# A change to a kernel

A Trainium2 kernel in raw Bass. Each change is traced through the code before it is run; then its result is given, and at the end why.

## The inputs

The reference program's inputs, by name, type and shape:

~~~text
dense_ctx: float32 [1024, 16]
ids: int32 [1024, 39]
tbl_0: float32 [1250, 16]
tbl_1: float32 [12500, 16]
tbl_2: float32 [125000, 16]
tbl_3: float32 [1000, 16]
tbl_4: float32 [125000, 16]
tbl_5: float32 [1250, 16]
tbl_6: float32 [125000, 16]
tbl_7: float32 [1250, 16]
tbl_8: float32 [125000, 16]
tbl_9: float32 [1000, 16]
tbl_10: float32 [125000, 16]
tbl_11: float32 [1250, 16]
tbl_12: float32 [125000, 16]
tbl_13: float32 [125000, 16]
tbl_14: float32 [1250, 16]
tbl_15: float32 [1250, 16]
tbl_16: float32 [125000, 16]
tbl_17: float32 [1000, 16]
tbl_18: float32 [125000, 16]
tbl_19: float32 [1000, 16]
tbl_20: float32 [12500, 16]
tbl_21: float32 [1000, 16]
tbl_22: float32 [1000, 16]
tbl_23: float32 [125000, 16]
tbl_24: float32 [1250, 16]
tbl_25: float32 [125000, 16]
tbl_26: float32 [125000, 16]
tbl_27: float32 [12500, 16]
tbl_28: float32 [1250, 16]
tbl_29: float32 [1000, 16]
tbl_30: float32 [1250, 16]
tbl_31: float32 [125000, 16]
tbl_32: float32 [125000, 16]
tbl_33: float32 [1250, 16]
tbl_34: float32 [1250, 16]
tbl_35: float32 [1000, 16]
tbl_36: float32 [12500, 16]
tbl_37: float32 [12500, 16]
tbl_38: float32 [1250, 16]
W_top1: float32 [208, 512]
b_top1: float32 [512]
W_top2: float32 [512, 256]
b_top2: float32 [256]
W_top3: float32 [256, 1]
L0_rec_W0: float32 [1521, 128]
L0_rec_W1: float32 [2496, 128]
~~~

## The kernel

This version passes the check below. Parts that the changes do not touch are left out, as marked.

~~~python
from contextlib import ExitStack
import numpy as np
import concourse.bass as bass
from concourse import mybir
ALU = mybir.AluOpType
ACT = mybir.ActivationFunctionType
AX = mybir.AxisListType
F32 = mybir.dt.float32
F32R = mybir.dt.float32r
BF16 = mybir.dt.bfloat16
I32 = mybir.dt.int32
P = 128
BATCH, FIELDS, DIM, MAPS = 1024, 39, 16, 128
NEXT = MAPS // 2
DENSE, TOP1, TOP2 = 16, 512, 256
BLOCKS = BATCH // P
QUARTERS = 4
TILES = BLOCKS * QUARTERS
DT = DIM // QUARTERS
BANK = 512
COLS = DT * P
PAIR = 2
WIDE = PAIR * COLS
SHIFTS = FIELDS // 2 + 1
# ... lines 25 to 65 stand in the diff
        if kind in TOWER and at < 0:
            kind = "-"
        layer = layer_of(kind)
        n = done.get((layer, at), 0)
        done[layer, at] = n + 1
        events.append((kind, at, PAIR * n))
# ... lines 72 to 88 stand in the diff
    for s in range(SHIFTS):
        for f in range(FIELDS):
            g = (f + s) % FIELDS
            a[s % REP * FIELDS + f, s // REP] = f * FIELDS + g
            if s:
# ... lines 94 to 107 stand in the diff
        for f in range(FIELDS):
            for g in {f, (f + s) % FIELDS}:
                fold[s % REP * FIELDS + f, s // REP, g] = -1 if s else 2
    return fold
def build(nc, ids, tables, sel_in, fold_in, w0a_in, w0b_in, w1_in, dense_in, top1_in, b1_in, top2_in, b2_in,
          top3_in, eye_in, out):
# ... lines 114 to 128 stand in the diff
        for kind, _, _ in events:
# ... lines 130 to 136 stand in the diff
    for e, (kind, tile, c) in enumerate(events):
# ... lines 138 to 151 stand in the diff
        n = upto[name][e] - back
        return None if n < 1 else upto[name].index(n)
    with ExitStack() as ctx:
        def sb(name, shape, dt=F32):
            return ctx.enter_context(nc.sbuf_tensor(name, shape, dt))
        def sem(name):
# ... lines 158 to 177 stand in the diff
        warm = sb("warm", [P, 1])
        feat_c = sb("feat_c", [P, P])
        feat_d = sb("feat_d", [P, P])
        act1 = sb("act1", [P, TOP1 // P, P])
        act2 = sb("act2", [P, TOP2 // P, P])
        top1 = sb("top1", [P, 2, TOP1])
        top2 = sb("top2", [P, TOP1 // P, TOP2])
        top3 = sb("top3", [P, TOP2 // P])
# ... lines 186 to 209 stand in the diff
        w_ready = sem("w_ready")
        sel_ready = sem("sel_ready")
        filled = sem("filled")
        copied = sem("copied")
        squared = sem("squared")
        multiplied = sem("multiplied")
# ... lines 216 to 222 stand in the diff
        direct_feats = sem("direct_feats")
        cur_feats = sem("cur_feats")
        top1_act = sem("top1_act")
        top2_act = sem("top2_act")
        y_ready = sem("y_ready")
        stored = sem("stored")
# ... lines 229 to 235 stand in the diff
                    slots_of(e, i)
# ... lines 237 to 250 stand in the diff
            return (e - head) // per_block, (e - head) % per_block
        @block.sync
# ... lines 253 to 275 stand in the diff
            def load_dense(b, i):
                src = dense_in[b] if isinstance(i, int) else dense_in[bass.ds(b + i, 1)].rearrange("a d n -> (a d) n")
# ... lines 278 to 300 stand in the diff
            sp.dma_start(b1[:], b1_in).then_inc(top_loaded, 16)
# ... lines 302 to 309 stand in the diff
            sp.dma_start(out, y_row[:, P:]).then_inc(stored, 16)
# ... lines 311 to 410 stand in the diff
                    dve.wait_ge(filled, through("fills", first["M", b - 1], i))
                dve.tensor_reduce(feat[lo:P, :], maps[lo:P, which].rearrange("p q (d b) -> p b (q d)", d=DT),
# ... lines 413 to 424 stand in the diff
                    if last["0", QUARTERS * c + QUARTERS - 1] + SUM_LAG == e:
                        sum_dims(0, feat_d, NEXT, c, i, direct_ready, direct_feats)
# ... lines 427 to 438 stand in the diff
            dve.wait_ge(sel_loaded, 32)
            dve.tensor_copy(sel[:].rearrange("p s m -> p (s m)"), stage_sel)
            dve.tensor_copy(eye[:], eye_f[:]).then_inc(sel_ready, 1)
# ... lines 442 to 488 stand in the diff
            def copy_y(e, b, i):
                at = (b + 1) * P + i * P
                to = y_row[:, at:at + P] if isinstance(i, int) else y_row[:, bass.ds(at, P)]
                act.copy(to, slot_of(e)[0:1, 1, 0:P]).then_inc(y_ready, 1)
            def tower(e, i):
                kind, b, _ = events[e]
                act.wait_ge(filled, through("fills", e, i))
                if kind == "M":
                    for m in range(TOP1 // P):
                        ins = act.activation(act1[:, m, :], slot_of(e)[:, 0, m * P:(m + 1) * P], ACT.Relu,
                                             bias=b1[:, m:m + 1])
                    ins.then_inc(top1_act, 1)
                    copy_y(e, b - 1, i)
                if kind == "N":
                    for m in range(TOP2 // P):
                        ins = act.activation(act2[:, m, :], slot_of(e)[:, 0, m * P:(m + 1) * P], ACT.Relu,
                                             bias=b2[:, m:m + 1])
                    ins.then_inc(top2_act, 1)
# ... lines 507 to 524 stand in the diff
            act.wait_ge(w_ready, 1)
            act.wait_ge(top_loaded, 5 * 16)
            timeline(act, slots_of)
        @block.tensor
        def _(pe):
            def third_layer(e, b, i):
                pe.wait_ge(top2_act, b + 2 + i)
                for q in range(TOP2 // P):
                    ins = pe.matmul(slot_of(e)[0:1, 1, 0:P], top3[:, q:q + 1], act2[:, q, :],
                                    start=(q == 0), stop=(q == TOP2 // P - 1))
                return ins
            def fill(e, i):
                kind, tile, c = events[e]
                was = user_before(e, "slots", SLOTS)
                if was is not None:
                    of, b = events[was][:2]
                    if of == "T":
# ... lines 542 to 555 stand in the diff
                    return
                if kind == "M":
                    third_layer(e, tile - 1, i)
                    pe.wait_ge(dense_loaded, 16 * (tile + 1) + i * 16)
                    pe.wait_ge(direct_feats, tile + 1 + i)
                    pe.wait_ge(cur_feats, tile + 1 + i)
                    for m in range(TOP1 // P):
                        for q, f in enumerate((feat_c, feat_d)):
                            ins = pe.matmul(to[:, 0, m * P:(m + 1) * P], top1[:, q, m * P:(m + 1) * P], f[:],
                                            start=(q == 0), stop=(q == 1))
                    ins.then_inc(filled, 1)
                    return
                if kind == "N":
                    pe.wait_ge(top1_act, tile + 1 + i)
                    for m in range(TOP2 // P):
                        for q in range(TOP1 // P):
                            ins = pe.matmul(to[:, 0, m * P:(m + 1) * P], top2[:, q, m * P:(m + 1) * P], act1[:, q, :],
                                            start=(q == 0), stop=(q == TOP1 // P - 1))
                    ins.then_inc(filled, 1)
                    return
                if kind == "T":
                    pe.wait_ge(split, 4 * (tile // QUARTERS) + 4 + i * 4)
                    flat = to[0:KR, 0, :].bitcast(BF16)
                    for d in range(DT):
# ... lines 580 to 636 stand in the diff
def kernel(**inputs):
    import concourse.bacc as bacc
    from concourse.bass_utils import run_bass_kernel_spmd
    nc = bacc.Bacc("TRN2", target_bir_lowering=False, num_devices=1)
    arrays = {}
    def given(name, a):
        a = np.ascontiguousarray(a)
        arrays[name] = a
        return nc.dram_tensor(name, a.shape, mybir.dt.from_np(a.dtype), kind="ExternalInput").ap()
    def rows_of(w, index):
        w = np.concatenate([w, np.zeros((1, w.shape[1]), w.dtype)])
        return w[index].reshape(index.shape[0], -1)
# ... lines 649 to 655 stand in the diff
    top1[:, 0] = t1[NEXT:NEXT + MAPS]
    top1[NEXT:, 1] = t1[0:NEXT]
    top1[0:DENSE, 1] = t1[NEXT + MAPS:]
# ... lines 659 to 665 stand in the diff
        given("w1_dram", rows_of(w1, w1_at)),
        given("dense_dram", np.asarray(inputs["dense_ctx"]).reshape(BLOCKS, P, DENSE).transpose(0, 2, 1)),
        given("top1_dram", top1),
        given("b1_dram", np.asarray(inputs["b_top1"]).reshape(-1, P).T),
        given("top2_dram", np.asarray(inputs["W_top2"]).reshape(-1, P, TOP2).transpose(1, 0, 2)),
        given("b2_dram", np.asarray(inputs["b_top2"]).reshape(-1, P).T),
        given("top3_dram", np.asarray(inputs["W_top3"]).reshape(-1, P).T),
        given("eye_dram", np.eye(P, dtype=np.float32)),
        nc.dram_tensor("y_dram", (1, BATCH), F32, kind="ExternalOutput").ap(),
# ... lines 675 to 677 left out
    return r.results[0]["y_dram"].reshape(BATCH, 1)
~~~

## The check

Each version is built for the chip and then run in the instruction-level simulator with its race detector on. The run must end, and the outputs must be finite and agree with the reference within bounds. A version can fail by a data race, a semaphore race, a deadlock, NaN or inf, wrong values, a read of memory that it has not written, or a refusal by the build. The simulator fills memory that was never written with NaN and refuses most reads of bytes that still belong to an earlier tile. The race detector takes semaphore waits and drains, with what follows from them, as order. Queue order serves between TensorE's matmuls and transposes, except in the row-tile case below; on another engine it does not order a compute instruction's write after an earlier compute instruction's read, whatever the distance. It also counts as data races, when nothing orders them, two engines on one PSUM bank and 32-partition quadrant, reads included; two matmuls from different row tiles of one tiling mode into one bank and quadrant; and two Pool instructions in which different Q7 cores both read or both write the same 16 partitions, the cores being counted from each operand's start partition. A wait on an engine's compute instruction covers its earlier compute instructions. Most reads of SBUF or PSUM bytes last written under another tensor's name are refused, padding included.

## Change 1, to the kernel above

~~~diff
--- before.py
+++ after.py
@@ -25,41 +25,47 @@
 REP = 3
 ROWS0 = REP * FIELDS
 CH0 = -(-SHIFTS // REP)
+PARTS = 3
+KR = PARTS * FIELDS
 CH1 = -(-FIELDS // 2)
-PARTS = 3
-SELS = CH0 + CH1
-STEPS0 = -(-CH0 // PAIR)
-BLOCK_EVENTS = ("1D01T0110110D11", "1D01101M011T0D11", "1DN0110110110D1T", "1D0110110110D1T")
-FIRST_EVENTS = ("1D1011010101D1T", "PDM0110101110D1T")
-LAST_EVENTS = ("1D0P1011011T0D1", "1D01101M1011T0D1", "1D01N1011011T0D1", "1101101101DT0D1",
-               "1D0P10110110TD1", "1D01101M10110TD1", "1D01NP01P01PT0D1", "1D0P10PP01PT0D1")
-AHEAD = {"1": 0, "P": 0, "D": 0, "0": 2, "Z": 2, "T": 3}
-LAYER0, LAYER1, TOWER = "0Z", "1PD", "MNY"
+FPAD = 2 * CH1
+TILE_EVENTS = "FF0F0F0F0FTFFFF"
+FIRST_EVENTS = "FFZFZFZFZFTFFFF"
+TOWER_AT = {1: (12, "M"), 2: (7, "N")}
+AHEAD = {"F": 0, "S": 0, "V": 0, "0": 1, "Z": 1, "T": 2}
+LAYER0, LAYER1, SPLITS, TOWER = "0Z", "FSV", "0ZSV", "MNY"
+HEAD_EVENTS = [("T", 0), ("T", 1)] + [("Z", 0)] * 4 + [("-", None)] * 3
+TAIL_EVENTS = [("-", None)] * 6 + [(k, BLOCKS - 1) for k in TOWER]
 RING = 4
-LOOK = 3
-PE_LOW_LAG = 1
-HEAD_EVENTS = [("T", 0), ("T", 1)] + [("Z", 0)] * STEPS0 + [("Z", 1)] * STEPS0 + [("T", 2)]
-TAIL_EVENTS = [("-", None)] * 6 + [(k, BLOCKS - 1) for k in TOWER]
-SLOTS = 3
-NBUF = 7
+XRING = 2
+SLOTS = 2
+NSPLIT = 4
 NSQ = 4
-NKEPT = 4
-STORE_LAG = 2
-LEAD = 5
+NPROD = 8
+FILL_LEAD = 3
+MULT_LEAD = 3
+ACT_LEAD = 2
+LOW_LEAD = 1
 LOW_LAG = 1
-RELU_LAG = 3
-HEAD_RELU_LAG = 1
+SPREAD_LEAD = 5
+STORE_LAG = 0
+RELU_LAG = 2
 SUM_LAG = RELU_LAG + 2
-GATHER_FIRST = 21
-FIRST_TABLES = 28
-GATHER_REST = 15
-SPLIT_AT = 18
-MOST = 36
+SPLIT_AT = 28
+GATHER_AT = 33
 def layer_of(kind):
     return "1" if kind in LAYER1 else "0" if kind in LAYER0 else kind
+def block_events():
+    tiles = []
+    for q in range(QUARTERS):
+        kinds = list(TILE_EVENTS)
+        if q in TOWER_AT:
+            at, kind = TOWER_AT[q]
+            kinds.insert(at, kind)
+        tiles.append("".join(kinds))
+    return tiles
 def plan():
     events, done = [], {}
-    tiles = FIRST_EVENTS + BLOCK_EVENTS[len(FIRST_EVENTS):] + BLOCK_EVENTS * (BLOCKS - 3) + LAST_EVENTS
     def add(kind, at):
         if kind in AHEAD and at >= TILES:
             return
@@ -72,17 +78,15 @@
     for kind, tile in HEAD_EVENTS:
         add(kind, tile)
     for t in range(TILES):
-        for kind in tiles[t]:
-            add(kind, t // QUARTERS - 1 if kind in TOWER else t + AHEAD[kind])
+        kinds = FIRST_EVENTS if t == 0 else block_events()[t % QUARTERS]
+        for kind in kinds:
+            if kind == "M" and t // QUARTERS > 0:
+                add("M", t // QUARTERS - 1)
+            else:
+                add(kind, t // QUARTERS - 1 if kind in TOWER else t + AHEAD[kind])
     for kind, b in TAIL_EVENTS:
         add(kind, b)
     return events
-def spread_steps():
-    found = set()
-    for kinds in FIRST_EVENTS + BLOCK_EVENTS + LAST_EVENTS:
-        steps = [k for k in kinds if k in LAYER1]
-        found |= {n for n, k in enumerate(steps) if k == "D"}
-    return sorted(found)
 def pairs():
     a = -np.ones((ROWS0, CH0), np.int64)
     b = -np.ones((ROWS0, CH0), np.int64)
@@ -94,14 +98,12 @@
                 b[s % REP * FIELDS + f, s // REP] = g * FIELDS + f
     return a, b
 def selections():
-    sel = np.zeros((PARTS, FIELDS, SELS, P), np.float32)
+    sel = np.zeros((PARTS, FIELDS, CH0, ROWS0), np.float32)
     for s in range(SHIFTS):
         for f in range(FIELDS):
             for g in (f, (f + s) % FIELDS):
                 sel[:, g, s // REP, s % REP * FIELDS + f] = 1
-    for f in range(FIELDS):
-        sel[:, f, CH0 + f // 2, f % 2 * NEXT:f % 2 * NEXT + NEXT] = 1
-    return sel.reshape(PARTS * FIELDS, SELS, P)
+    return sel.reshape(KR, CH0, ROWS0)
 def own_squares():
     fold = np.zeros((ROWS0, CH0, FIELDS), np.float32)
     for s in range(SHIFTS):
@@ -114,15 +116,11 @@
     events = plan()
     n_ev = len(events)
     head = len(HEAD_EVENTS)
-    per_block = sum(map(len, BLOCK_EVENTS))
+    per_block = sum(map(len, block_events()))
     block_at = [head + per_block * b for b in range(BLOCKS)]
-    KR = PARTS * FIELDS
-    SPREAD = spread_steps()
-    FIELDS_STEP = 2 * PAIR
-    NF = FIELDS_STEP * len(SPREAD)
-    assert all(step * FIELDS_STEP >= MOST or (step + 1) * FIELDS_STEP <= MOST for step in SPREAD)
-    counted = {"fills": "T1P" + LAYER0 + TOWER, "slots": "T1P" + LAYER0 + TOWER, "steps": LAYER0 + LAYER1,
-               "copies": "T", "steps0": LAYER0, "steps1": LAYER1, "kept": "PD", "low_v": "1Z", "low_p": "0PD"}
+    split_chunks = [c for c in range(0, CH1, PAIR) if any(k in "SV" and at == c for k, _, at in events)]
+    counted = {"fills": "T" + LAYER0 + TOWER, "slots": "T" + LAYER0 + TOWER, "copies": "T", "steps0": LAYER0,
+               "splits": SPLITS, "steps1": LAYER1, "native": "F", "rounds": "SV", "low_v": "ZV", "low_p": "0S"}
     upto = {}
     for name, kinds in counted.items():
         n, upto[name] = 0, []
@@ -130,7 +128,8 @@
             n += kind in kinds
             upto[name].append(n)
     a_block = {name: to[block_at[2]] - to[block_at[1]] for name, to in upto.items()}
-    assert not (a_block["slots"] % SLOTS or a_block["steps"] % NBUF or a_block["steps0"] % NSQ or a_block["kept"] % NKEPT)
+    assert not (a_block["slots"] % SLOTS or a_block["splits"] % NSPLIT or a_block["steps0"] % NSQ
+                or a_block["steps1"] % NPROD)
     def through(name, e, i):
         return upto[name][e] + i * a_block[name]
     first, last = {}, {}
@@ -138,14 +137,16 @@
         layer = layer_of(kind)
         first.setdefault((layer, tile), e)
         last[layer, tile] = e
-    first_spread = min(e for e, event in enumerate(events) if event[0] == "D")
-    last_spread = {tile: e for e, (kind, tile, _) in enumerate(events) if kind == "D"}
-    def buf(e):
-        return (upto["steps"][e] - 1) % NBUF
+    def opens(e):
+        return first[layer_of(events[e][0]), events[e][1]] == e
+    def closes(e):
+        return last[layer_of(events[e][0]), events[e][1]] == e
+    def prod(e):
+        return (upto["steps1"][e] - 1) % NPROD
+    def half(e):
+        return (upto["splits"][e] - 1) % NSPLIT
     def sq(e):
         return (upto["steps0"][e] - 1) % NSQ
-    def kept(e):
-        return (upto["kept"][e] - 1) % NKEPT
     def slot_of(e):
         return slot[(upto["slots"][e] - 1) % SLOTS]
     def user_before(e, name, back):
@@ -158,20 +159,22 @@
             return ctx.enter_context(nc.semaphore(name))
         ids_now = sb("ids_now", [P, FIELDS], I32)
         rows = sb("rows", [P, FIELDS * DIM])
-        rows_kept = sb("rows_kept", [P, DIM, NF])
-        xrows = sb("xrows", [NF, RING, COLS])
+        rows_kept = sb("rows_kept", [P, DIM, FPAD])
+        xrows = sb("xrows", [FPAD, XRING, COLS])
         rest = sb("rest", [P, DIM, FIELDS])
         parts = sb("parts", [P, DIM, PARTS, FIELDS], BF16)
         xparts = sb("xparts", [KR, RING, COLS], BF16)
-        hid = sb("hid", [P, RING, COLS])
         maps = sb("maps", [P, 2, QUARTERS, COLS])
         squares = sb("squares", [P, NSQ, WIDE])
-        products = sb("products", [P, NKEPT, WIDE])
-        zh = sb("zh", [P, NBUF, WIDE], F32R)
-        zl = sb("zl", [P, NBUF, WIDE], F32R)
-        wh = sb("wh", [P, SELS, MAPS], F32R)
-        wl = sb("wl", [P, SELS, MAPS], F32R)
-        sel = sb("sel", [KR, SELS, P], BF16)
+        products = sb("products", [P, NPROD, WIDE])
+        zh = sb("zh", [P, NSPLIT, WIDE], F32R)
+        zl = sb("zl", [P, NSPLIT, WIDE], F32R)
+        w0h = sb("w0h", [ROWS0, CH0, MAPS], F32R)
+        w0l = sb("w0l", [ROWS0, CH0, MAPS], F32R)
+        w1 = sb("w1", [P, CH1, MAPS])
+        w1h = sb("w1h", [P, CH1, MAPS], F32R)
+        w1l = sb("w1l", [P, CH1, MAPS], F32R)
+        sel = sb("sel", [KR, CH0, ROWS0], BF16)
         fold = sb("fold", [ROWS0, CH0, FIELDS])
         eye = sb("eye", [P, P], BF16)
         eye_f = sb("eye_f", [P, P])
@@ -186,24 +189,23 @@
         b1 = sb("b1", [P, TOP1 // P])
         b2 = sb("b2", [P, TOP2 // P])
         y_row = sb("y_row", [1, P + BATCH])
-        x_dram = nc.dram_tensor("x_dram", (RING, 2, NF // 2, COLS), F32, kind="Internal").ap()
-        stage_sel = maps[:].rearrange("p a q c -> p (a q c)")[0:KR, 0:SELS * P]
-        stage_w1 = squares[:].rearrange("p a c -> p (a c)")[:, 0:CH1 * MAPS]
-        stage_w0a = squares[:].rearrange("p a c -> p (a c)")[0:ROWS0, CH1 * MAPS:SELS * MAPS]
+        x_dram = nc.dram_tensor("x_dram", (RING, 2, CH1, COLS), F32, kind="Internal").ap()
+        stage_sel = maps[:].rearrange("p a q c -> p (a q c)")[0:KR, 0:CH0 * ROWS0]
+        stage_w0a = squares[:].rearrange("p a c -> p (a c)")[0:ROWS0, 0:CH0 * MAPS]
         stage_w0b = products[:, 0, 0:CH0 * MAPS][0:ROWS0]
         psum = ctx.enter_context(nc.psum_tensor("psum", [P, 8, BANK], F32))
         slot = [psum[:, PAIR * s:PAIR * s + PAIR, :] for s in range(SLOTS)]
-        acc = [psum[:, SLOTS * PAIR + s, :] for s in range(2)]
+        acc = [psum[:, 4 + s, :] for s in range(2)]
+        hid = psum[:, 6:8, :]
         ids_loaded = sem("ids_loaded")
-        w_loaded = sem("w_loaded")
+        w0_loaded = sem("w0_loaded")
+        w1_loaded = sem("w1_loaded")
         sel_loaded = sem("sel_loaded")
         top_loaded = sem("top_loaded")
-        gathered_most = sem("gathered_most")
         gathered = sem("gathered")
-        split_most = sem("split_most")
         split = sem("split")
         setup_v = sem("setup_v")
-        spread = [sem(f"spread{n}") for n in range(NKEPT)]
+        spread = [sem(f"spread{n}") for n in range(NPROD)]
         x_stored = [sem(f"x_stored{n}") for n in range(RING)]
         dense_loaded = sem("dense_loaded")
         folded = sem("folded")
@@ -216,7 +218,8 @@
         rounded = sem("rounded")
         low_v = sem("low_v")
         low_p = sem("low_p")
-        summed = sem("summed")
+        split_done = sem("split_done")
+        native_done = sem("native_done")
         hid_ready = sem("hid_ready")
         direct_ready = sem("direct_ready")
         cur_ready = sem("cur_ready")
@@ -229,7 +232,7 @@
         block = ctx.enter_context(nc.Block())
         loop_from, loop_to = 1, BLOCKS - 2
         def timeline(engine, slots_of):
-            for e in range(-max(LOOK, LEAD), block_at[loop_from]):
+            for e in range(-max(FILL_LEAD, SPREAD_LEAD), block_at[loop_from]):
                 slots_of(e, 0)
             with engine.Fori(0, loop_to - loop_from) as i:
                 for e in range(block_at[loop_from], block_at[loop_from + 1]):
@@ -237,14 +240,15 @@
             for e in range(block_at[loop_to], n_ev + SUM_LAG):
                 slots_of(e, 0)
         def wait_low(engine, e, i):
-            if events[e][0] in "1Z":
+            if events[e][0] in "ZV":
                 engine.wait_ge(low_v, through("low_v", e, i))
             else:
                 engine.wait_ge(low_p, through("low_p", e, i))
-        def spreads(e):
-            return sum(events[x][0] == "D" and kept(x) == kept(e) for x in range(e + 1))
-        def rows_in(b):
-            return 16 * (FIELDS * (b + 1) - MOST)
+        def wait_read(engine, e, i):
+            if events[e][0] == "F":
+                engine.wait_ge(native_done, through("native", e, i))
+            else:
+                wait_low(engine, e, i)
         def kind_of(e):
             return events[e][0] if 0 <= e < n_ev else None
         def place_of(e):
@@ -253,23 +257,22 @@
         def _(sp):
             def spread_x(e, i):
                 _, tile, c = events[e]
-                was = user_before(e, "kept", NKEPT)
+                was = user_before(e, "steps1", NPROD)
                 if was is not None:
-                    wait_low(sp, was, i)
-                if e == first_spread:
+                    wait_read(sp, was, i)
+                if opens(e) and tile == 0:
                     sp.wait_ge(x_stored[0], 16)
-                row = FIELDS_STEP * SPREAD.index(c // PAIR)
-                for half in range(2):
-                    if half and e == last_spread[tile] and tile + 1 < TILES:
+                for h in range(2):
+                    if h and closes(e) and tile + 1 < TILES:
                         sp.wait_ge(x_stored[(tile + 1) % RING], 16 * ((tile + 1) // RING + 1) + i * 16)
-                    src = x_dram[tile % RING, half, row // 2:row // 2 + PAIR, :]
-                    sp.dma_start(products[half * NEXT:half * NEXT + NEXT, kept(e), :].rearrange("p (n c) -> p n c", n=PAIR),
-                                 src.partition_broadcast(NEXT)).then_inc(spread[kept(e)], 16)
+                    src = x_dram[tile % RING, h, c:c + PAIR, :]
+                    sp.dma_start(products[h * NEXT:h * NEXT + NEXT, prod(e), :].rearrange("p (n c) -> p n c", n=PAIR),
+                                 src.partition_broadcast(NEXT)).then_inc(spread[prod(e)], 16)
             def store_x(e, i):
                 tile = events[e][1]
                 sp.wait_ge(copied, through("copies", e, i))
                 sp.dma_start(x_dram[tile % RING].rearrange("h n c -> (h n) c"),
-                             xrows[:, tile % RING, :]).then_inc(x_stored[tile % RING], 16)
+                             xrows[:, tile % XRING, :]).then_inc(x_stored[tile % RING], 16)
             def load_ids(b, i):
                 src = ids[b] if isinstance(i, int) else ids[bass.ds(b + i, 1)].rearrange("a p f -> (a p) f")
                 sp.dma_start(ids_now[:], src).then_inc(ids_loaded, 16)
@@ -278,23 +281,23 @@
                 sp.dma_start(feat_d[0:DENSE, :], src).then_inc(dense_loaded, 16)
             def slots_of(e, i):
                 b, at = place_of(e)
-                if kind_of(e + LEAD) == "D":
-                    spread_x(e + LEAD, i)
                 if kind_of(e - STORE_LAG) == "T":
                     store_x(e - STORE_LAG, i)
-                if e >= head and at == GATHER_FIRST - 3 and b + 2 < BLOCKS:
-                    sp.wait_ge(gathered, rows_in(b + 1) + i * (16 * FIELDS))
+                if kind_of(e + SPREAD_LEAD) in tuple(LAYER1):
+                    spread_x(e + SPREAD_LEAD, i)
+                if e >= head and at == GATHER_AT - 3 and b + 2 < BLOCKS:
+                    sp.wait_ge(gathered, 16 * FIELDS * (b + 2) + i * (16 * FIELDS))
                     load_ids(b + 2, i)
                 if kind_of(e - 1) == "M" and events[e - 1][1] + 1 < BLOCKS:
                     sp.wait_ge(filled, through("fills", e - 1, i))
                     load_dense(events[e - 1][1] + 1, i)
             load_ids(0, 0)
-            sp.dma_start(stage_w0a, w0a_in).then_inc(w_loaded, 16)
-            sp.dma_start(stage_w0b, w0b_in).then_inc(w_loaded, 16)
-            sp.dma_start(fold[:], fold_in).then_inc(w_loaded, 16)
-            sp.dma_start(stage_w1, w1_in).then_inc(w_loaded, 16)
+            sp.dma_start(stage_w0a, w0a_in).then_inc(w0_loaded, 16)
+            sp.dma_start(stage_w0b, w0b_in).then_inc(w0_loaded, 16)
+            sp.dma_start(fold[:], fold_in).then_inc(w0_loaded, 16)
             sp.dma_start(stage_sel, sel_in).then_inc(sel_loaded, 16)
             sp.dma_start(eye_f[:], eye_in).then_inc(sel_loaded, 16)
+            sp.dma_start(w1[:].rearrange("p c m -> p (c m)"), w1_in).then_inc(w1_loaded, 16)
             sp.dma_start(top1[:], top1_in).then_inc(top_loaded, 16)
             sp.dma_start(top2[:], top2_in).then_inc(top_loaded, 16)
             sp.dma_start(top3[:], top3_in).then_inc(top_loaded, 16)
@@ -302,8 +305,7 @@
             sp.dma_start(b2[:], b2_in).then_inc(top_loaded, 16)
             sp.wait_ge(setup_v, 1)
             load_dense(0, 0)
-            sp.wait_ge(gathered_most, 16 * MOST)
-            sp.wait_ge(gathered, rows_in(0))
+            sp.wait_ge(gathered, 16 * FIELDS)
             load_ids(1, 0)
             timeline(sp, slots_of)
             sp.wait_ge(y_ready, BLOCKS + 1)
@@ -311,100 +313,85 @@
             sp.wait_ge(stored, 16)
         @block.gpsimd
         def _(pool):
-            def gather(f, signal):
+            def gather(f):
                 pool.indirect_dma_start(rows[:, f * DIM:(f + 1) * DIM], None, tables[f],
-                                        bass.IndirectOffsetOnAxis(ap=ids_now[:, f:f + 1], axis=0)).then_inc(signal, 16)
-            def gather_share(tables_, n, of):
-                k = len(tables_)
-                for f in tables_[k * n // of:k * (n + 1) // of]:
-                    gather(f, gathered)
+                                        bass.IndirectOffsetOnAxis(ap=ids_now[:, f:f + 1], axis=0)).then_inc(gathered, 16)
+            def gather_share(n, of):
+                for f in range(FIELDS * n // of, FIELDS * (n + 1) // of):
+                    gather(f)
+            def low0(e, i):
+                pool.wait_ge(squared, through("steps0", e, i))
+                w = COLS * min(PAIR, CH0 - events[e][2])
+                pool.tensor_tensor(zl[0:ROWS0, half(e), 0:w], squares[0:ROWS0, sq(e), 0:w],
+                                   zh[0:ROWS0, half(e), 0:w].bitcast(F32), ALU.subtract).then_inc(low_p, 1)
+            def low1(e, i):
+                pool.wait_ge(rounded, through("rounds", e, i))
+                pool.tensor_tensor(zl[:, half(e), :], products[:, prod(e), :], zh[:, half(e), :].bitcast(F32),
+                                   ALU.subtract).then_inc(low_p, 1)
+            tail = per_block - GATHER_AT
             def slots_of(e, i):
                 if e < 0:
                     return
                 b, at = place_of(e)
-                start = GATHER_FIRST if e >= head else per_block - head
-                if at == start and b + 2 < BLOCKS:
+                if kind_of(e + LOW_LEAD) == "0":
+                    low0(e + LOW_LEAD, i)
+                if kind_of(e + LOW_LEAD) == "S":
+                    low1(e + LOW_LEAD, i)
+                if e < head:
+                    return
+                if at == GATHER_AT and b + 2 < BLOCKS:
                     pool.wait_ge(ids_loaded, 16 * (b + 3) + i * 16)
-                    pool.wait_ge(split, 4 * (b + 1) + 2 + i * 4)
-                s = e - LOW_LAG
-                if kind_of(s) == "0":
-                    pool.wait_ge(squared, through("steps0", s, i))
-                    k, q, w = buf(s), sq(s), COLS * min(PAIR, CH0 - events[s][2])
-                    pool.tensor_tensor(zl[0:ROWS0, k, 0:w], squares[0:ROWS0, q, 0:w],
-                                       zh[0:ROWS0, k, 0:w].bitcast(F32), ALU.subtract).then_inc(low_p, 1)
-                if kind_of(s) in ("P", "D"):
-                    pool.wait_ge(rounded, through("steps1", s, i))
-                    pool.tensor_tensor(zl[:, buf(s), :], products[:, kept(s), :], zh[:, buf(s), :].bitcast(F32),
-                                       ALU.subtract).then_inc(low_p, 1)
-                if at >= start and b + 2 < BLOCKS:
-                    gather_share(range(FIRST_TABLES), at - start, per_block - start)
-                if at < GATHER_REST and 0 <= b < BLOCKS - 1:
-                    gather_share(range(FIRST_TABLES, FIELDS), at, GATHER_REST)
+                    pool.wait_ge(split, 4 * (b + 2) + i * 4)
+                if at >= GATHER_AT and b + 2 < BLOCKS:
+                    gather_share(at - GATHER_AT, tail + SPLIT_AT - 4)
+                if at < SPLIT_AT - 4 and 0 < b < BLOCKS - 1:
+                    gather_share(tail + at, tail + SPLIT_AT - 4)
             pool.wait_ge(ids_loaded, 16)
             for f in range(FIELDS):
-                gather(f, gathered_most if f < MOST else gathered)
+                gather(f)
+            pool.wait_ge(ids_loaded, 32)
+            pool.wait_ge(split, 4)
+            for f in range(FIELDS):
+                gather(f)
             timeline(pool, slots_of)
         @block.vector
         def _(dve):
             rows_df = rows[:].rearrange("p (f d) -> p d f", d=DIM)
-            def split_step(n, f0, f1):
-                src, left = rows_df[:, :, f0:f1], rest[:, :, f0:f1]
+            def split_step(n):
                 if n == 0:
-                    for k, step in enumerate(SPREAD):
-                        lo, hi = step * FIELDS_STEP, (step + 1) * FIELDS_STEP
-                        if f0 <= lo and hi <= f1:
-                            to = rows_kept[:].rearrange("p d (h n) -> p d n h", h=2)[:, :, k * PAIR:(k + 1) * PAIR, :]
-                            dve.tensor_copy(to, rows_df[:, :, lo:hi].rearrange("p d (n h) -> p d n h", h=2))
-                    return dve.tensor_copy(parts[:, :, 0, f0:f1], src)
+                    dve.tensor_copy(rows_kept[:, :, 0:FIELDS], rows_df)
+                    return dve.tensor_copy(parts[:, :, 0, :], rows_df)
                 if n == 1:
-                    return dve.tensor_tensor(left, src, parts[:, :, 0, f0:f1], ALU.subtract)
+                    return dve.tensor_tensor(rest[:], rows_df, parts[:, :, 0, :], ALU.subtract)
                 if n == 2:
-                    return dve.tensor_copy(parts[:, :, 1, f0:f1], left)
-                return dve.tensor_tensor(parts[:, :, 2, f0:f1], left, parts[:, :, 1, f0:f1], ALU.subtract)
-            def split_first_rows():
-                dve.wait_ge(gathered_most, 16 * MOST)
-                for n in range(4):
-                    if n > 0:
-                        dve.wait_ge(split_most, n)
-                    split_step(n, 0, MOST).then_inc(split_most, 1)
-                dve.wait_ge(gathered, rows_in(0))
-                for n in range(4):
-                    if n > 0:
-                        dve.wait_ge(split, n)
-                    split_step(n, MOST, FIELDS).then_inc(split, 1)
+                    return dve.tensor_copy(parts[:, :, 1, :], rest[:])
+                return dve.tensor_tensor(parts[:, :, 2, :], rest[:], parts[:, :, 1, :], ALU.subtract)
             def split_rows(n, b, i):
                 if n == 0:
-                    dve.wait_ge(gathered, rows_in(b) + i * (16 * FIELDS))
-                    dve.wait_ge(filled, through("fills", first["T", QUARTERS * b - 1], i))
+                    dve.wait_ge(gathered, 16 * FIELDS * (b + 1) + i * (16 * FIELDS))
+                    if b > 0:
+                        dve.wait_ge(filled, through("fills", first["T", QUARTERS * b - 1], i))
                 else:
                     dve.wait_ge(split, 4 * b + n + i * 4)
-                split_step(n, 0, FIELDS).then_inc(split, 1)
+                split_step(n).then_inc(split, 1)
             def multiply(e, i):
-                kind, tile, c = events[e]
-                if c == 0:
+                _, tile, _ = events[e]
+                if opens(e):
                     dve.wait_ge(hid_ready, tile + 1 + i * QUARTERS)
-                to = products[:, kept(e), :].rearrange("p (a b) -> p a b", a=PAIR)
-                if kind == "D":
-                    src = to
-                    dve.wait_ge(spread[kept(e)], 32 * spreads(e) + i * (32 * a_block["kept"] // NKEPT))
-                else:
-                    src = slot_of(e)
-                    dve.wait_ge(filled, through("fills", e, i))
-                    if kind == "1":
-                        to = src
-                    elif user_before(e, "kept", NKEPT) is not None:
-                        wait_low(dve, user_before(e, "kept", NKEPT), i)
-                dve.tensor_tensor(to, src, hid[:, tile % RING:tile % RING + 1, :].to_broadcast([P, PAIR, COLS]),
+                uses = sum(k in LAYER1 and prod(x) == prod(e) for x, (k, _, _) in enumerate(events[:e + 1]))
+                dve.wait_ge(spread[prod(e)], 32 * uses + i * (32 * a_block["steps1"] // NPROD))
+                to = products[:, prod(e), :].rearrange("p (a b) -> p a b", a=PAIR)
+                dve.tensor_tensor(to, to, hid[:, tile % 2:tile % 2 + 1, :].to_broadcast([P, PAIR, COLS]),
                                   ALU.mult).then_inc(multiplied, 1)
             def low0(e, i):
                 dve.wait_ge(squared, through("steps0", e, i))
                 w = COLS * min(PAIR, CH0 - events[e][2])
-                dve.tensor_tensor(zl[0:ROWS0, buf(e), 0:w], squares[0:ROWS0, sq(e), 0:w],
-                                  zh[0:ROWS0, buf(e), 0:w].bitcast(F32), ALU.subtract).then_inc(low_v, 1)
-            def low(e, i):
-                dve.wait_ge(rounded, through("steps1", e, i))
-                dve.tensor_tensor(zl[:, buf(e), :], slot_of(e).rearrange("p a b -> p (a b)"),
-                                  zh[:, buf(e), :].bitcast(F32), ALU.subtract).then_inc(low_v, 1)
+                dve.tensor_tensor(zl[0:ROWS0, half(e), 0:w], squares[0:ROWS0, sq(e), 0:w],
+                                  zh[0:ROWS0, half(e), 0:w].bitcast(F32), ALU.subtract).then_inc(low_v, 1)
+            def low1(e, i):
+                dve.wait_ge(rounded, through("rounds", e, i))
+                dve.tensor_tensor(zl[:, half(e), :], products[:, prod(e), :], zh[:, half(e), :].bitcast(F32),
+                                  ALU.subtract).then_inc(low_v, 1)
             def sum_dims(which, feat, lo, b, i, ready, feats):
                 dve.wait_ge(ready, QUARTERS * (b + 1) + i * QUARTERS)
                 if b > 0:
@@ -413,12 +400,12 @@
                                   AX.X, ALU.add).then_inc(feats, 1)
             def slots_of(e, i):
                 b, at = place_of(e)
-                if kind_of(e) in ("1", "P", "D"):
-                    multiply(e, i)
-                if kind_of(e - LOW_LAG) == "1":
-                    low(e - LOW_LAG, i)
-                if kind_of(e - LOW_LAG) == "Z":
-                    low0(e - LOW_LAG, i)
+                if kind_of(e + MULT_LEAD) in tuple(LAYER1):
+                    multiply(e + MULT_LEAD, i)
+                if kind_of(e + LOW_LEAD) == "Z":
+                    low0(e + LOW_LEAD, i)
+                if kind_of(e + LOW_LEAD) == "V":
+                    low1(e + LOW_LEAD, i)
                 if e >= head and b + 1 < BLOCKS and SPLIT_AT <= at < SPLIT_AT + 4:
                     split_rows(at - SPLIT_AT, b + 1, i)
                 for c in range(BLOCKS):
@@ -427,12 +414,11 @@
                     if last["1", QUARTERS * c + QUARTERS - 1] + SUM_LAG == e:
                         sum_dims(1, feat_c, 0, c, i, cur_ready, cur_feats)
             dve.memset(act2[:], 0.0).then_inc(top2_act, 1)
+            dve.memset(rows_kept[:], 0.0)
             dve.memset(feat_d[0:NEXT, :], 0.0).then_inc(setup_v, 1)
-            w0h = wh[0:ROWS0, 0:CH0, :].rearrange("p c m -> p (c m)")
-            w0l = wl[0:ROWS0, 0:CH0, :].rearrange("p c m -> p (c m)")
-            w1h = wh[:, CH0:SELS, :].rearrange("p c m -> p (c m)")
-            w1l = wl[:, CH0:SELS, :].rearrange("p c m -> p (c m)")
-            dve.wait_ge(w_loaded, 64)
+            w0h_flat = w0h[:].rearrange("p c m -> p (c m)")
+            w0l_flat = w0l[:].rearrange("p c m -> p (c m)")
+            dve.wait_ge(w0_loaded, 48)
             dve.tensor_tensor(stage_w0a, stage_w0a, stage_w0b, ALU.add).then_inc(setup_v, 1)
             dve.wait_ge(setup_v, 2)
             dve.tensor_scalar(stage_w0a, stage_w0a, 0.5, None, ALU.mult).then_inc(setup_v, 1)
@@ -442,47 +428,62 @@
             dve.wait_ge(folded, 1)
             dve.tensor_copy(stage_w0a[0:FIELDS, 0:MAPS], acc[0][0:FIELDS, 0:MAPS]).then_inc(setup_v, 1)
             dve.wait_ge(setup_v, 4)
-            dve.tensor_copy(w0h, stage_w0a)
-            dve.tensor_copy(w1h, stage_w1).then_inc(setup_v, 1)
-            dve.wait_ge(setup_v, 5)
-            dve.tensor_tensor(w0l, stage_w0a, w0h.bitcast(F32), ALU.subtract)
-            dve.tensor_tensor(w1l, stage_w1, w1h.bitcast(F32), ALU.subtract).then_inc(w_ready, 1)
-            split_first_rows()
+            dve.tensor_copy(w0h_flat, stage_w0a).then_inc(setup_v, 1)
+            dve.wait_ge(w1_loaded, 16)
+            for c in split_chunks:
+                dve.tensor_copy(w1h[:, c:c + PAIR, :], w1[:, c:c + PAIR, :]).then_inc(setup_v, 1)
+            dve.wait_ge(setup_v, 5 + len(split_chunks))
+            for c in split_chunks:
+                dve.tensor_tensor(w1l[:, c:c + PAIR, :], w1[:, c:c + PAIR, :], w1h[:, c:c + PAIR, :].bitcast(F32),
+                                  ALU.subtract)
+            dve.tensor_tensor(w0l_flat, stage_w0a, w0h_flat.bitcast(F32), ALU.subtract).then_inc(w_ready, 1)
+            for n in range(4):
+                split_rows(n, 0, 0)
             timeline(dve, slots_of)
         @block.scalar
         def _(act):
             def copy_out(e, i):
+                tile = events[e][1]
                 act.wait_ge(filled, through("fills", e, i))
+                if tile >= RING:
+                    act.wait_ge(filled, through("fills", last["0", tile - RING], i))
                 src = slot_of(e)[0:KR, 0, :].bitcast(BF16)[:, 0:COLS]
-                act.copy(xparts[:, events[e][1] % RING, :], src)
-                act.copy(xrows[:, events[e][1] % RING, :], slot_of(e)[0:NF, 1, :]).then_inc(copied, 1)
+                act.copy(xparts[:, tile % RING, :], src)
+                if tile >= XRING:
+                    n = (tile - XRING) // RING + 1
+                    act.wait_ge(x_stored[(tile - XRING) % RING], 16 * n + i * 16)
+                act.copy(xrows[:, tile % XRING, :], slot_of(e)[0:FPAD, 1, :]).then_inc(copied, 1)
             def square(e, i):
                 act.wait_ge(filled, through("fills", e, i))
                 was = user_before(e, "steps0", NSQ)
                 if was is not None:
                     wait_low(act, was, i)
-                if upto["steps"][e] > NBUF:
-                    act.wait_ge(summed, through("steps", e, i) - NBUF)
+                if upto["splits"][e] > NSPLIT:
+                    act.wait_ge(split_done, through("splits", e, i) - NSPLIT)
                 n = min(PAIR, CH0 - events[e][2])
                 src = slot_of(e)[0:ROWS0, 0:n, :].rearrange("p a b -> p (a b)")
                 act.activation(squares[0:ROWS0, sq(e), 0:n * COLS], src, ACT.Square)
-                act.activation(zh[0:ROWS0, buf(e), 0:n * COLS], src, ACT.Square).then_inc(squared, 1)
+                act.activation(zh[0:ROWS0, half(e), 0:n * COLS], src, ACT.Square).then_inc(squared, 1)
             def round_high(e, i):
                 act.wait_ge(multiplied, through("steps1", e, i))
-                if upto["steps"][e] > NBUF:
-                    act.wait_ge(summed, through("steps", e, i) - NBUF)
-                src = slot_of(e).rearrange("p a b -> p (a b)") if kind_of(e) == "1" else products[:, kept(e), :]
-                act.copy(zh[:, buf(e), :], src).then_inc(rounded, 1)
+                if upto["splits"][e] > NSPLIT:
+                    act.wait_ge(split_done, through("splits", e, i) - NSPLIT)
+                act.copy(zh[:, half(e), :], products[:, prod(e), :]).then_inc(rounded, 1)
             def relu0(tile, i):
-                a = acc[(tile + 1) % 2]
-                act.wait_ge(summed, through("steps", last["0", tile], i))
-                act.activation(hid[0:NEXT, tile % RING, :], a[0:NEXT], ACT.Relu)
-                act.activation(hid[NEXT:P, tile % RING, :], a[0:NEXT], ACT.Relu).then_inc(hid_ready, 1)
+                a = acc[tile % 2]
+                act.wait_ge(split_done, through("splits", last["0", tile], i))
+                if tile >= 2:
+                    act.wait_ge(multiplied, through("steps1", last["1", tile - 2], i))
+                act.activation(hid[0:NEXT, tile % 2, :], a[0:NEXT], ACT.Relu)
+                act.activation(hid[NEXT:P, tile % 2, :], a[0:NEXT], ACT.Relu).then_inc(hid_ready, 1)
                 if tile >= QUARTERS and tile % QUARTERS == 0:
                     act.wait_ge(direct_feats, tile // QUARTERS + i)
                 act.activation(maps[NEXT:P, 0, tile % QUARTERS, :], a[NEXT:P], ACT.Relu).then_inc(direct_ready, 1)
             def relu1(tile, i):
-                act.wait_ge(summed, through("steps", last["1", tile], i))
+                e = last["1", tile]
+                act.wait_ge(native_done, through("native", e, i))
+                if upto["rounds"][e]:
+                    act.wait_ge(split_done, through("splits", e, i))
                 if tile >= QUARTERS and tile % QUARTERS == 0:
                     act.wait_ge(cur_feats, tile // QUARTERS + i)
                 act.activation(maps[:, 1, tile % QUARTERS, :], acc[tile % 2], ACT.Relu).then_inc(cur_ready, 1)
@@ -507,18 +508,18 @@
                 if kind == "Y":
                     copy_y(e, b, i)
             def slots_of(e, i):
-                if kind_of(e) in ("1", "P", "D"):
-                    round_high(e, i)
-                if kind_of(e) in ("M", "N", "Y"):
-                    tower(e, i)
-                if kind_of(e) in ("0", "Z"):
-                    square(e, i)
-                if kind_of(e) == "T":
-                    copy_out(e, i)
+                if kind_of(e + ACT_LEAD) in ("S", "V"):
+                    round_high(e + ACT_LEAD, i)
+                if kind_of(e + ACT_LEAD) in ("M", "N", "Y"):
+                    tower(e + ACT_LEAD, i)
+                if kind_of(e + ACT_LEAD) in ("0", "Z"):
+                    square(e + ACT_LEAD, i)
+                if kind_of(e + ACT_LEAD) == "T":
+                    copy_out(e + ACT_LEAD, i)
                 for tile in range(TILES):
-                    if last["0", tile] + (RELU_LAG if last["0", tile] >= head else HEAD_RELU_LAG) == e:
+                    if last["0", tile] + RELU_LAG == e:
                         relu0(tile, i)
-                    if last["1", tile] + RELU_LAG == e:
+                    if last["1", tile] + RELU_LAG - 1 == e:
                         relu1(tile, i)
             act.wait_ge(sel_loaded, 32)
             act.activation(warm[:], eye_f[:, 0:1], ACT.Square)
@@ -542,14 +543,10 @@
                         pe.wait_ge(copied, through("copies", was, i))
                     elif of in LAYER0:
                         pe.wait_ge(squared, through("steps0", was, i))
-                    elif of == "P":
-                        pe.wait_ge(multiplied, through("steps1", was, i))
                     elif of == "M":
                         pe.wait_ge(y_ready, b + 1 + i)
-                    elif of == "N":
+                    else:
                         pe.wait_ge(top2_act, b + 2 + i)
-                    else:
-                        pe.wait_ge(low_v, through("low_v", was, i))
                 to = slot_of(e)
                 if kind == "Y":
                     third_layer(e, tile, i).then_inc(filled, 1)
@@ -580,57 +577,67 @@
                         src = parts[:, tile % QUARTERS * DT + d, :, :].rearrange("p r f -> p (r f)")
                         pe.transpose(flat[:, d * P:(d + 1) * P], src, eye[:])
                     for d in range(DT):
-                        ins = pe.transpose(to[0:NF, 1, d * P:(d + 1) * P],
+                        ins = pe.transpose(to[0:FPAD, 1, d * P:(d + 1) * P],
                                            rows_kept[:, tile % QUARTERS * DT + d, :], eye_f[:])
                     ins.then_inc(filled, 1)
                     return
-                if kind in LAYER0 and c == 0:
+                if opens(e):
                     pe.wait_ge(copied, through("copies", first["T", tile], i))
-                m, s, end = (ROWS0, c, CH0) if kind in LAYER0 else (P, CH0 + c, SELS)
-                for n in range(min(PAIR, end - s)):
-                    ins = pe.matmul(to[0:m, n, :], sel[:, s + n, 0:m], xparts[:, tile % RING, :], start=True, stop=True)
+                for n in range(min(PAIR, CH0 - c)):
+                    ins = pe.matmul(to[0:ROWS0, n, :], sel[:, c + n, :], xparts[:, tile % RING, :],
+                                    start=True, stop=True)
                 ins.then_inc(filled, 1)
-            def product(e, i, low):
+            def wait_acc(e, i):
+                kind, tile, _ = events[e]
+                if opens(e) and kind in LAYER0 and tile >= 2:
+                    pe.wait_ge(cur_ready, tile - 1 + i * QUARTERS)
+                if opens(e) and kind in LAYER1:
+                    pe.wait_ge(direct_ready, tile + 1 + i * QUARTERS)
+            def native(e, i):
+                _, tile, c = events[e]
+                wait_acc(e, i)
+                pe.wait_ge(multiplied, through("steps1", e, i))
+                for n in range(PAIR):
+                    ins = pe.matmul(acc[tile % 2], w1[:, c + n, :], products[:, prod(e), n * COLS:(n + 1) * COLS],
+                                    start=(opens(e) and n == 0), stop=(closes(e) and n == PAIR - 1))
+                ins.then_inc(native_done, 1)
+            def high(e, i):
                 kind, tile, c = events[e]
-                k = buf(e)
-                r, w, end = (ROWS0, c, CH0) if kind in LAYER0 else (P, CH0 + c, SELS)
-                a = acc[(tile + 1) % 2] if kind in LAYER0 else acc[tile % 2]
-                chunks = range(min(PAIR, end - w))
-                if low:
-                    wait_low(pe, e, i)
-                    for n in chunks:
-                        ins = pe.matmul(a, wh[0:r, w + n, :], zl[0:r, k, n * COLS:(n + 1) * COLS],
-                                        start=False, stop=(w + n == end - 1))
-                    ins.then_inc(summed, 1)
-                    return
-                if c == 0 and kind in LAYER0 and tile == 2:
-                    pe.wait_ge(direct_ready, 1)
-                if c == 0 and kind in LAYER0 and tile >= 3:
-                    pe.wait_ge(cur_ready, tile - 2 + i * QUARTERS)
-                if c == 0 and kind in LAYER1:
-                    pe.wait_ge(direct_ready, min(tile + 2, TILES) + i * QUARTERS)
+                wait_acc(e, i)
                 if kind in LAYER0:
                     pe.wait_ge(squared, through("steps0", e, i))
+                    r, end, hs, ls = ROWS0, CH0, w0h, w0l
                 else:
-                    pe.wait_ge(rounded, through("steps1", e, i))
+                    pe.wait_ge(rounded, through("rounds", e, i))
+                    r, end, hs, ls = P, CH1, w1h, w1l
+                for n in range(min(PAIR, end - c)):
+                    for w in (hs, ls):
+                        pe.matmul(acc[tile % 2], w[0:r, c + n, :], zh[0:r, half(e), n * COLS:(n + 1) * COLS],
+                                  start=(opens(e) and n == 0 and w is hs), stop=False)
+            def low(e, i):
+                kind, tile, c = events[e]
+                wait_low(pe, e, i)
+                r, end, hs = (ROWS0, CH0, w0h) if kind in LAYER0 else (P, CH1, w1h)
+                chunks = range(min(PAIR, end - c))
                 for n in chunks:
-                    for w_ in (wh, wl):
-                        pe.matmul(a, w_[0:r, w + n, :], zh[0:r, k, n * COLS:(n + 1) * COLS],
-                                  start=(c == 0 and n == 0 and w_ is wh), stop=False)
+                    ins = pe.matmul(acc[tile % 2], hs[0:r, c + n, :], zl[0:r, half(e), n * COLS:(n + 1) * COLS],
+                                    start=False, stop=(closes(e) and n == chunks[-1]))
+                ins.then_inc(split_done, 1)
             def slots_of(e, i):
-                if kind_of(e) in tuple(LAYER0 + LAYER1):
-                    product(e, i, low=False)
-                if kind_of(e + LOOK) in tuple("T1P" + LAYER0 + TOWER):
-                    fill(e + LOOK, i)
-                if kind_of(e - PE_LOW_LAG) in tuple(LAYER0 + LAYER1):
-                    product(e - PE_LOW_LAG, i, low=True)
+                if kind_of(e) == "F":
+                    native(e, i)
+                if kind_of(e) in tuple(SPLITS):
+                    high(e, i)
+                if kind_of(e + FILL_LEAD) in tuple("T" + LAYER0 + TOWER):
+                    fill(e + FILL_LEAD, i)
+                if kind_of(e - LOW_LAG) in tuple(SPLITS):
+                    low(e - LOW_LAG, i)
             pe.wait_ge(setup_v, 3)
             for c in range(CH0):
                 ins = pe.matmul(acc[0][0:FIELDS, 0:MAPS], fold[:, c, :], stage_w0a[:, c * MAPS:(c + 1) * MAPS],
                                 start=(c == 0), stop=(c == CH0 - 1))
             ins.then_inc(folded, 1)
             pe.wait_ge(sel_ready, 1)
-            pe.wait_ge(split_most, 4)
             pe.wait_ge(w_ready, 1)
             pe.wait_ge(top_loaded, 5 * 16)
             timeline(pe, slots_of)
@@ -649,7 +656,7 @@
     w0 = np.asarray(inputs["L0_rec_W0"])
     w1 = np.asarray(inputs["L0_rec_W1"])
     a, b = pairs()
-    w1_at = np.arange(CH1)[None, :] * P + np.arange(P)[:, None]
+    w1_at = (np.arange(CH1)[None, :] + CH1 * (np.arange(P)[:, None] // NEXT)) * NEXT + np.arange(P)[:, None] % NEXT
     w1_at[w1_at >= FIELDS * NEXT] = -1
     t1 = np.asarray(inputs["W_top1"])
     top1 = np.zeros((P, 2, TOP1), t1.dtype)
@@ -659,7 +666,7 @@
     args = [
         given("ids_dram", np.asarray(inputs["ids"]).reshape(BLOCKS, P, FIELDS)),
         [given(f"tbl_{f}_dram", np.asarray(inputs[f"tbl_{f}"])) for f in range(FIELDS)],
-        given("sel_dram", selections().reshape(PARTS * FIELDS, SELS * P)),
+        given("sel_dram", selections().reshape(KR, CH0 * ROWS0)),
         given("fold_dram", own_squares()),
         given("w0a_dram", rows_of(w0, a)),
         given("w0b_dram", rows_of(w0, b)),
~~~

### Trace

1. Hunks in order.
 - Constants: a layer-1 step is now "F" (native fp32); TILE_EVENTS, leads and ring sizes are replaced, with SLOTS=2, NSPLIT=4, NPROD=8, XRING=2.
 - plan: M/N are inserted by block_events.
 - selections: sel shrinks to [117,7,117].
 - Build counters: splits, native, rounds; opens/closes/prod/half.
 - SBUF: new w0h, w0l, w1, w1h, w1l; xrows is [40,2,512]; hid moves to PSUM banks 6-7.
 - Semaphores: w0_loaded, w1_loaded, split_done, native_done, spread[8].
 - SP: spread_x for every F. Pool: new gather shares. DVE: split, multiply, low. ACT: square, relu0, relu1, copy_out. PE: native, high, low, fill. Host: w1_at.

2. Plan counts. "FF0F0F0F0FTFFFF" holds 10 F, 4 "0" and 1 T. F gives c=0..18, hence 20=CH1 chunks; "0" gives c=0,2,4,6 with CH0=7. A block has 4*15+2=62 events. Per block slots=4+16+2=22 (mod 2 is 0), splits=16 (mod 4 is 0), steps1=40 (mod 8 is 0), so the assert holds. head=9. No S or V occurs, so split_chunks is empty and `dve.wait_ge(setup_v, 5 + len(split_chunks))` waits for 5: memset, add, scale, fold copy and w0h copy make exactly 5.

3. Space. Products 32768, squares, maps, zh and zl 16384 each, three w1 tensors 30720, rest about 47 KiB: near 176 KB per partition, below 208 KiB. PSUM: slots 0-3, acc 4-5, hid 6-7.

4. Setup reads. w1 is read by PE in native, yet PE never waits w1_loaded. DVE does, `dve.wait_ge(w1_loaded, 16)`, before the instruction that increments w_ready, and PE waits w_ready. w1h and w1l are never written; are they read? high/low pick them only for layer 1 splits, which do not exist. stage_w0b sits in products[0]: the first spread there follows `x_stored[0]`, which follows copied, filled and PE's w_ready. stage_w0a in squares is last read by the instruction that carries w_ready, awaited by ACT.

5. rows_kept column 39. `dve.memset(rows_kept[:], 0.0)` is followed by the setup_v memset, whose count DVE awaits (>=2) before split_rows writes columns 0..38. PE's transposes wait split. The 40 rows become x_dram[h, n] with field h*20+n; w1_at uses field c+20*(p//64), and field 39 has index -1, a zero row. Multiplied hid halves are copies of one another, so values agree.

6. products ring. For F number 9, spread_x waits native_done of F number 1, so PE has finished with buffer 0. Multiply waits 32*uses, two DMAs per use, plus 32*5 per trip. Two uses never overlap in flight because of native_done. native waits multiplied.

7. x_dram and xrows. Store of tile 4 overwrites x_dram[0], read by tile 0's spreads. T(4) lies in tile 2; PE issued tile 0's natives, each after multiplied and thus after spread, before that fill; filled, copied and store follow. xrows: copy_out(2) waits x_stored[0]>=16; in the loop T(6) waits x_stored[0]>=32+16i, the store of tile 4. Reading the next tile: the wait before the closing h=1 DMA of tile t covers tile t+1; tile 7 asks x_stored[0]>=48+16i, correct. xparts: copy_out waits the last selection fill of tile-4.

8. hid in PSUM. The Trainium skill's PSUM page says two engines on one bank and quadrant collide, reads included. ACT writes bank 6+tile%2. Could DVE still read it for tile-2? relu0 waits `multiplied` through last["1", tile-2]. DVE's read for tile waits hid_ready at the opening F. Between them DVE is on the other bank. In multiply only one input is PSUM, which that page permits.

9. acc banks. Layer 0 of t and layer 1 of t share acc[t%2]. Layer 1 waits direct_ready>=t+1, the last read of relu0(t). Layer 0 of t+2 waits cur_ready>=t+1, i.e. relu1(t). Interleaved with layer 1 of t is only layer 0 of t+1, in the other bank, so no start flag clears an open group. acc[0]'s fold use ends before w_ready.

10. Slots. With two slots, a fill waits squared, copied, y_ready or top2_act of the user two back. DVE no longer reads slots. M(b) release: y_ready b+1, with copy_y its last ACT operation; N(b): top2_act b+2, counting the memset.

11. zh/zl/squares. ACT waits split_done minus 4, whose PE low waited low_v or low_p; squares wait wait_low four steps back. zl's writer follows squared, so PE's old read is done.

12. Gathers. Block 1 is gathered before the timeline after split 4 and ids 32. In block b, at 33..61 issue shares 0..28 of 53 for b+2, and at 0..23 of block b+1 issue 29..52: all 39 fields. Split at 28 waits gathered 624*(b+2); load_ids at 30 waits the same; Pool at 33 waits split 4*(b+2), issued at 28..31. Block 6 finishes block 7. No count can be met by other gathers, since new ones need the ids load that follows the wait.

13. The loop with static b=0. sum_dims(1) for c=0 falls in block 1's first slots, where `if b > 0` drops the M wait even for i>=1. Is feat_c still read by M of the preceding block? It waits cur_ready of that block's last tile, hence native_done of PE instructions queued after that M fill. A wait on PE covers its earlier instructions, so the order stands.

14. Deadlock. Head: Z at 2..5; low0(5) at DVE slot 4, PE low at 6, relu0 at ACT 7, while multiply(9) sits at DVE slot 6 and needs nothing later from DVE. Middle: T(4b+3) is event 25, split at 28, T(4b+4) at 42 filled at PE slot 39. Towers: M at 27 filled at slot 24 needs cur_feats from slot 3; N follows at 38. In the tail, with last F at L, M is L+7, its fill at L+4 and sum_dims at DVE slot L+4; N and Y follow in order. y_ready reaches 9.

15. Same-engine DVE reuse of rest: n=1 waits split 4b+1, covering older reads; parts and rows_kept wait filled of the last T. Row tiles: operands all start at partition 0, K above 64.

16. Weighing: nothing remained open. The riskiest new access is hid in PSUM under ACT and DVE, closed by `act.wait_ge(multiplied, through("steps1", last["1", tile - 2], i))`. The left-out unchanged lines carry small residual doubt. The forecast is a pass.

Verdict before the run: it passes the check (chance of passing: 86 in 100).

### Result

The version passed the check. It also gave the right result on a Trainium2 chip.

## Why change 1 passed

A near version deadlocked:

~~~text
DeadlockException: Deadlock detected!
simulate(): machine quiescent with 17 timeline(s) still parked — deadlock:
  core 0 I-1395: parked on SemWait { wait: SyncWait { sync_type: semaphore, id: 133, ant_name: Some("hid_ready"), wait_mode: sem_ge_imm, wait_value: Some(1), wait_reg: None }, receive_overhead_ns: 11 }
  core 0 I-1871: parked on SemWait { wait: SyncWait { sync_type: semaphore, id: 131, ant_name: Some("split_done"), wait_mode: sem_ge_imm, wait_value: Some(4), wait_reg: None }, receive_overhead_ns: 8 }
[cut]
~~~

From that version to this one:

~~~diff
--- before.py
+++ after.py
@@ -35,5 +35,5 @@
 AHEAD = {"F": 0, "S": 0, "V": 0, "0": 1, "Z": 1, "T": 2}
 LAYER0, LAYER1, SPLITS, TOWER = "0Z", "FSV", "0ZSV", "MNY"
-HEAD_EVENTS = [("T", 0), ("T", 1)] + [("Z", 0)] * 4
+HEAD_EVENTS = [("T", 0), ("T", 1)] + [("Z", 0)] * 4 + [("-", None)] * 3
 TAIL_EVENTS = [("-", None)] * 6 + [(k, BLOCKS - 1) for k in TOWER]
 RING = 4
@@ -48,5 +48,5 @@
 LOW_LEAD = 1
 LOW_LAG = 1
-SPREAD_LEAD = 9
+SPREAD_LEAD = 5
 STORE_LAG = 0
 RELU_LAG = 2
@@ -261,7 +261,9 @@
                 if was is not None:
                     wait_read(sp, was, i)
-                if opens(e):
-                    sp.wait_ge(x_stored[tile % RING], 16 * (tile // RING + 1) + i * 16)
+                if opens(e) and tile == 0:
+                    sp.wait_ge(x_stored[0], 16)
                 for h in range(2):
+                    if h and closes(e) and tile + 1 < TILES:
+                        sp.wait_ge(x_stored[(tile + 1) % RING], 16 * ((tile + 1) // RING + 1) + i * 16)
                     src = x_dram[tile % RING, h, c:c + PAIR, :]
                     sp.dma_start(products[h * NEXT:h * NEXT + NEXT, prod(e), :].rearrange("p (n c) -> p n c", n=PAIR),
~~~

The version holds because the head lets DVE issue every `low0` of tile 0 before it waits at the first product. With three "-" entries the Z events are 2 to 5 and the first F is event 9. `if kind_of(e + MULT_LEAD) in tuple(LAYER1):` issues that multiply at DVE slot 6, after `low0` of event 5 at slot 4. PE's lows, `split_done` 4, `relu0(0)` and `hid_ready` 1 can then follow.

In the near version the first F is event 6, so its multiply falls at DVE slot 3. It waits `hid_ready` >= 1 ahead of `low0` of events 4 and 5. `split_done` can reach only 2, while `relu0(0)` waits for 4. The printed part of the message shows just these two waits. It names no engine, but in the code only `multiply` on DVE waits `hid_ready`, and the first wait on ACT for `split_done` >= 4 is that of `relu0(0)`.

A second cycle is likely there on SP. Lead 9 puts the first spread at slot -3, where it waits `x_stored[0]`, but `store_x` of tile 0 is issued at slot 0. The printed part of the message does not show it. Lead 5 with first F at 9 puts that spread at slot 4, after both head stores.

The rule comes from the code: each engine issues in program order, so a wait blocks the later increment on its own queue.

The trace in hindsight. The forecast was right. Step 14 decided it: "low0(5) at DVE slot 4, PE low at 6, relu0 at ACT 7, while multiply(9) sits at DVE slot 6" recounts correctly and is the order the near version lacked. The gap is SP: steps 6 and 7 count spread and store semaphores but never compare the issue slots, first spread at 4 against the head stores at 0 and 1. Step 16 ranks `hid` in PSUM as the riskiest access, while the near run points to head order. The result settles the doubt in step 16 over left-out lines for this check and the chip run; no other step leans on them.

To carry over. When a change shifts per-engine leads or the length of a head schedule, list for the first trip the issue slot of each wait and of every increment it needs, and check that no engine waits ahead of its own instruction in that chain.
